# A change to a kernel

A Trainium2 kernel in raw Bass. Each change is traced through the code before it is run; then its result is given, and at the end why.

## The inputs

From the reference program:

~~~python
kernel_name = 'mk_gnn_ffn_d4_gnn_r16_c83fb4'
~~~

The reference program's inputs, by name, type and shape:

~~~text
x: float32 [3125, 256]
src: int32 [50000]
dst: int32 [50000]
edge_attr_256: float32 [50000, 256]
L0_gnn_W: float32 [256, 256]
L0_gnn_b: float32 [256]
L0_ffn_Wr: float32 [256, 8]
L0_ffn_W1s: float32 [256, 1024]
L0_ffn_b1s: float32 [1024]
L0_ffn_W2s: float32 [1024, 256]
L0_ffn_b2s: float32 [256]
L0_ffn_W1p: float32 [8, 256, 1024]
L0_ffn_b1p: float32 [8, 1024]
L0_ffn_W2p: float32 [8, 1024, 256]
L0_ffn_b2p: float32 [8, 256]
L1_gnn_W1: float32 [256, 512]
L1_gnn_b1: float32 [512]
L1_gnn_bn_gamma: float32 [512]
L1_gnn_bn_beta: float32 [512]
L1_gnn_W2: float32 [512, 256]
L1_gnn_b2: float32 [256]
L1_gnn_ln_w: float32 [256]
L1_gnn_ln_b: float32 [256]
L1_gnn_gn_w: float32 [256]
L1_gnn_gn_b: float32 [256]
L1_gnn_gn_ms: float32 [256]
L1_ffn_router_w: float32 [32, 256]
L1_ffn_router_b: float32 [32]
L1_ffn_W1: float32 [32, 256, 64]
L1_ffn_b1: float32 [32, 64]
L1_ffn_W2: float32 [32, 64, 256]
L1_ffn_b2: float32 [32, 256]
L2_gnn_W_s: float32 [256, 256]
L2_gnn_W_t: float32 [256, 256]
L2_gnn_W_attn: float32 [1, 256]
L2_gnn_W_fc: float32 [256, 256]
L2_gnn_b_fc: float32 [256]
L2_ffn_gate_w: float32 [256, 16]
L2_ffn_gate_b: float32 [16]
L2_ffn_w1: float32 [16, 256, 512]
L2_ffn_b1: float32 [16, 512]
L2_ffn_w2: float32 [16, 512, 256]
L2_ffn_b2: float32 [16, 256]
L2_ffn_gamma: float32 [256]
L2_ffn_beta: float32 [256]
L3_gnn_W: float32 [256, 256]
L3_gnn_attn_l: float32 [4, 64]
L3_gnn_attn_r: float32 [4, 64]
L3_ffn_W_fx: float32 [256, 512]
L3_ffn_b_fx: float32 [512]
L3_ffn_W_x: float32 [256, 512]
L3_ffn_b_x: float32 [512]
L3_ffn_W_slice: float32 [64, 64]
L3_ffn_b_slice: float32 [64]
L3_ffn_W_q: float32 [64, 64]
L3_ffn_W_k: float32 [64, 64]
L3_ffn_W_v: float32 [64, 64]
L3_ffn_W_out: float32 [512, 256]
L3_ffn_b_out: float32 [256]
L3_ffn_temperature: float32 [1, 8, 1, 1]
~~~

## The kernel

This version passes the check below. Parts that the changes do not touch are left out, as marked.

~~~python
from contextlib import ExitStack
import numpy as np
import concourse.bass as bass
import concourse.mybir as mybir
F32 = mybir.dt.float32
I32 = mybir.dt.int32
U32 = mybir.dt.uint32
BF16 = mybir.dt.bfloat16
F16 = mybir.dt.float16
ALU = mybir.AluOpType
ACT = mybir.ActivationFunctionType
AXX = mybir.AxisListType.X
ENG = mybir.EngineType
N = 3125
D = 256
T = 25
PT = 125
NE = 50000
EC = 391
NTE = 415
EP = 416
BIG = 1.0e30
# ... lines 23 to 27 left out
    def n(self, count):
        assert 0 < count <= self.total, (count, self.total)
        return self.sem, self.base + count * self.step
# ... lines 31 to 34 left out
    def up(self):
        self.raised += 1
        assert self.raised <= self.total, self.total
        return self.sem, self.step
# ... lines 39 to 41 left out
    def up(self, k):
        return self.marks[k % len(self.marks)].up
    def n(self, k):
        return self.marks[k % len(self.marks)].n(k // len(self.marks) + 1)
# ... lines 46 to 49 left out
    def up(self):
        self.count += 1
        return self.sem, 1
# ... lines 53 to 55 left out
class Kit:
    def __init__(self, nc, ctx, a, out):
# ... lines 58 to 62 left out
        self.bank = [ctx.enter_context(nc.psum_tensor(f"bank{i}", [128, 512], F32)) for i in range(8)]
        self.met = self.semaphore("met")
        self.own_v = Own(self.semaphore("own_v"))
        self.own_a = Own(self.semaphore("own_a"))
# ... lines 67 to 71 left out
        self.ident = self.cst[:, 0:128]
# ... lines 73 to 87 left out
        self.lane = sb("lane", [128, 1])
        self.wtD = sb("wtD", [128, EP])
        self.wtS = sb("wtS", [128, EP])
# ... lines 91 to 95 left out
        self.mv = sb("mv", [128, T * 2])
        self.sd = sb("sd", [128, T])
        self.rs = sb("rs", [128, T])
        self.wb = sb("wb", [128, D])
        self.w_size, self.g_size = 32768, 6144
        self.big = sb("big", [128, self.w_size])
# ... lines 102 to 106 left out
        self.tabB = self.dram("tabB", [N, 386 + D + 2])
# ... lines 108 to 116 left out
    def semaphore(self, name):
# ... lines 118 to 125 left out
    def g(self, cols, dt=F32):
        o = self.g_at
        self.g_at += cols
        assert self.g_at <= self.g_size, self.g_at
        x = self.small[:, o:o + cols]
        return x if dt is F32 else x.bitcast(dt)
    def mark(self, total, step=1, keep=False, kind="sig"):
        spare = self.spare[kind]
        phys = spare.pop(0) if spare and not keep else [self.semaphore(kind), 0]
        m = Mark(phys[0], phys[1], total, step)
        phys[1] += total * step
        if not keep:
            self.open.append((kind, phys))
        self.every.append(m)
        return m
    def dma(self, total=1, keep=False, kind="dma"):
        return self.mark(total, 16, keep, kind)
    def ring(self, slots, total, kind="dma", keep=False):
        return Ring([self.dma((total - r + slots - 1) // slots, keep, kind) for r in range(min(slots, total))])
# ... lines 145 to 149 left out
        at = self.loads[self.n_loads % len(self.loads)]
# ... lines 151 to 160 left out
    def xt(self, t):
        return self.X[:, t * D:(t + 1) * D]
    def values(self, etype, ap, hi):
        _, vals = self.nc.values_load_multi_w_load_instructions(
            ap, engines=(etype,), min_val=0, max_val=hi,
            skip_runtime_bounds_check_because="tile numbers are sums of comparisons, bounded by the shapes")
# ... lines 167 to 175 left out
    def __init__(self, K, etype, table, hi, length=EP):
        self.K, self.etype, self.table, self.hi, self.length = K, etype, table, hi, length
# ... lines 178 to 181 left out
def ln_tile(K, v, t, src, last=None):
# ... lines 183 to 186 left out
    def __init__(self, K, fresh=False):
        self.K = K
        self.var, self.root = (K.mark(1) if fresh else None), K.mark(1)
    def scalar(self, a):
        K = self.K
# ... lines 192 to 196 left out
        K = self.K
# ... lines 198 to 200 left out
def ln_apply(K, v, t, o, src=None):
# ... lines 202 to 205 left out
        self.K, self.n, self.C, self.TP, self.wt, self.slot, self.row = K, n, C, TP, wt, slot, row
# ... lines 207 to 212 left out
        self.totals, self.sums, self.rows = K.mark(1), K.mark(1), K.mark(1)
# ... lines 214 to 217 left out
        K, n, C, own = self.K, self.n, self.C, self.K.own_v
# ... lines 219 to 233 left out
        K, n, C, TP, own, b = self.K, self.n, self.C, self.TP, self.K.own_v, self.K.bank[7]
# ... lines 235 to 297 left out
    def tensor(self, p):
        K, n, b = self.K, self.n, self.K.bank[7]
        p.wait_ge(*self.totals.n(1))
        p.matmul(b[:, 0:n], K.tri[0:PT, :], self.tot[0:PT, 0:n], start=True, stop=True)
        p.matmul(b[:, 64:64 + n], K.ones[0:PT, :], self.tot[0:PT, 0:n], start=True, stop=True).then_inc(*self.sums.up)
class Rank:
    def __init__(self, K, oh, sc, x, al):
        self.K, self.oh, self.sc, self.x = K, oh, sc, x
# ... lines 306 to 311 left out
        self.totals, self.sums = K.mark(1, keep=True), K.mark(1, keep=True)
# ... lines 313 to 315 left out
        own = self.K.own_v
# ... lines 317 to 332 left out
    def pick(self, v, i):
# ... lines 334 to 340 left out
    def tensor(self, p):
        b = self.K.bank[7]
        p.wait_ge(*self.totals.n(1))
        p.matmul(b[:, 0:T], self.K.tri, self.tot[:, 0:T], start=True, stop=True)
        p.matmul(b[:, 64:64 + T], self.K.ones, self.tot[:, 0:T], start=True, stop=True).then_inc(*self.sums.up)
    def starts(self, v):
        own, b = self.K.own_v, self.K.bank[7]
# ... lines 348 to 370 left out
        own = self.K.own_v
# ... lines 372 to 385 left out
        K = self.K
# ... lines 387 to 393 left out
        self.K = K
# ... lines 395 to 400 left out
        self.at = K.w_at
        self.rank = Rank(K, self.oh, self.sc, self.x, W)
        self.of, self.code, self.lo, self.hi = (W(EC) for _ in range(4))
# ... lines 404 to 422 left out
        self.rows = K.mark(1)
        self.root_d, self.ready = K.mark(1), K.mark(1)
        self.normed, self.flipped, self.turned, self.product, self.stored = (K.mark(T) for _ in range(5))
# ... lines 426 to 428 left out
        K, a = self.K, self.K.a
# ... lines 430 to 441 left out
        K = self.K
# ... lines 443 to 453 left out
        K, own, r = self.K, self.K.own_v, self.rank
# ... lines 455 to 550 left out
    def tensor(self, p):
        K = self.K
        p.wait_ge(*self.t_cst)
        self.rank.tensor(p)
        windows = self.oh[:, 0:T * EC].rearrange("p (i c) -> p i c", c=EC)
        for c in range(EC):
            p.wait_ge(*self.oneh.n(c + 1))
            p.matmul(K.bank[6][0:PT, 0:T], self.ohl[c % 6][:, 0:PT], windows[:, :, c], start=(c == 0), stop=(c == EC - 1)).then_inc(*self.deg.up)
        p.wait_ge(*self.t_w)
        for e in range(self.NP):
            p.wait_ge(*self.place.n(e + 1))
            for b in range(2):
                m = p.matmul(K.bank[b][:, 0:EP], self.pl[e // 4 % 3][b][:, e % 4 * 128:e % 4 * 128 + 128], self.ptile[e % 4], start=(e == 0), stop=(e == self.NP - 1))
            m.then_inc(*self.placed.up)
            if e % 10 == 7 and e // 10 < T:
                t = e // 10
                p.wait_ge(*self.normed.n(t + 1))
                if t >= 2:
                    p.wait_ge(*self.turned.n(t - 1))
                p.transpose(K.bank[2 + t % 2][:, 0:PT], self.xn[t % 2][0:PT, 0:128], K.ident[0:PT, 0:PT])
                p.transpose(K.bank[2 + t % 2][:, 128:128 + PT], self.xn[t % 2][0:PT, 128:256], K.ident[0:PT, 0:PT]).then_inc(*self.flipped.up)
            if e % 10 == 2 and 1 <= e // 10 <= T:
                t = e // 10 - 1
                p.wait_ge(*self.turned.n(t + 1))
                if t >= 2:
                    p.wait_ge(*self.stored.n(t - 1))
                for c in range(2):
                    m = p.matmul(K.bank[4 + t % 2][0:PT, 0:D], pair(self.xT[t % 2], PT)[:, c, :], self.wmat[:, c * D:(c + 1) * D], start=(c == 0), stop=(c == 1))
                m.then_inc(*self.product.up)
    def scalar(self, a):
        K = self.K
# ... lines 582 to 598 left out
        K = self.K
# ... lines 600 to 612 left out
        self.K, self.sort = K, sort
        self.rank = Rank(K, sort.oh, sort.sc, sort.x[:, T * D:T * D + 2 * EC], K.W)
        self.ini = K.W(EP, I32)
        self.ini_s, self.preset, self.rows = K.dma(keep=True), K.mark(1, keep=True), K.mark(1, keep=True)
        self.of = K.W(EC)
    def sync(self, s):
        K = self.K
# ... lines 620 to 623 left out
        K, own, r = self.K, self.K.own_v, self.rank
# ... lines 625 to 666 left out
    def tensor(self, p, step):
        if step == 92:
            self.rank.tensor(p)
class SourceScatter:
    def __init__(self, K, sort):
        self.K, self.sort = K, sort
# ... lines 673 to 675 left out
        K = self.K
# ... lines 677 to 688 left out
class EdgeRows:
    NB = 5
    REST = 128 * EP
    def __init__(self, K, sort):
        self.K, self.sort = K, sort
# ... lines 694 to 698 left out
        self.indexed, self.cleared, self.last = K.mark(1, keep=True), K.mark(1), K.dma()
# ... lines 700 to 703 left out
    def vector(self, v):
        K, own, r = self.K, self.K.own_v, self.sort.rank
        lane, col = K.lane[:, 0:1], K.iotaT
# ... lines 707 to 731 left out
        K = self.K
# ... lines 733 to 740 left out
        K = self.K
# ... lines 742 to 747 left out
        K = self.K
# ... lines 749 to 762 left out
    def __init__(self, K, n_stores, fresh=False):
        self.K = K
# ... lines 765 to 767 left out
        self.normed, self.flipped, self.turned = K.mark(T), K.mark(T), K.mark(T)
# ... lines 769 to 773 left out
    def transpose(self, p, t):
        K = self.K
        p.wait_ge(*self.normed.n(t + 1))
        if t >= 2:
            p.wait_ge(*self.turned.n(t - 1))
        p.transpose(K.bank[t % 2][:, 0:PT], self.xn[t % 2][0:PT, 0:128], K.ident[0:PT, 0:PT])
        p.transpose(K.bank[t % 2][:, 128:128 + PT], self.xn[t % 2][0:PT, 128:256], K.ident[0:PT, 0:PT]).then_inc(*self.flipped.up)
# ... lines 781 to 795 left out
class EdgeSum:
    RG, RO, LAG = 8, 4, 3
    def __init__(self, K, acc, edge_rows=None, beside=None):
        self.K, self.acc, self.edge_rows, self.beside = K, acc, edge_rows, beside
# ... lines 800 to 802 left out
        self.oneh, self.summed, self.added = K.mark(NTE), K.mark(NTE), K.mark(NTE)
# ... lines 804 to 808 left out
        K = self.K
# ... lines 810 to 821 left out
    def vector(self, v):
        K, acc = self.K, self.acc
        at = Offsets(K, ENG.DVE, K.wiD, 24 * 256)
        for i in range(1, NTE + self.LAG):
# ... lines 826 to 835 left out
            if i >= self.LAG:
                k = i - self.LAG
                rows = acc[0:PT, bass.ds(at.at(k), D)]
# ... lines 839 to 851 left out
    def tensor(self, p):
        for k in range(NTE):
            p.wait_ge(*self.oneh.n(k + 1))
            if self.edge_rows:
                p.wait_ge(*self.message.n(k + 1))
            else:
                p.wait_ge(*self.got.n(k))
            if k >= 4:
                p.wait_ge(*self.added.n(k - 3))
            p.matmul(self.K.bank[k % 4][0:PT, 0:D], self.oh[k % self.RO][:, 0:PT], self.gb[k % self.RG], start=True, stop=True).then_inc(*self.summed.up)
            if self.beside:
                self.beside.tensor(p, k)
class L0Out:
    def __init__(self, K, acc, t_b):
        self.K, self.acc, self.t_b = K, acc, t_b
        self.scaled, self.joined, self.counted, self.known = (K.mark(T) for _ in range(4))
    def vector(self, v):
        K = self.K
# ... lines 870 to 887 left out
class Moe:
    def __init__(self, K, layer, E, top, F, NT, key, router, rbias, ecols, shared=False, post=None, side=None):
        self.K, self.layer, self.E, self.top, self.F, self.NT, self.ecols, self.shared = K, layer, E, top, F, NT, ecols, shared
# ... lines 891 to 894 left out
        K.w_at, K.g_at = 0, 0
# ... lines 896 to 917 left out
        kept = K.w_at, K.g_at
# ... lines 919 to 931 left out
        self.normed, self.flipped, self.turned = K.mark(T), K.mark(T), K.mark(T)
# ... lines 933 to 951 left out
        K.g_at = kept[1]
# ... lines 953 to 967 left out
        K.w_at, K.g_at = (0 if top == 2 else kept[0]), kept[1]
# ... lines 969 to 973 left out
        self.shift, self.back = g(T), g(T)
# ... lines 975 to 989 left out
        K, a, E = self.K, self.K.a, self.E
# ... lines 991 to 1008 left out
        K = self.K
# ... lines 1010 to 1019 left out
        K, own = self.K, self.K.own_v
# ... lines 1021 to 1027 left out
        K, E, n = self.K, self.E, hi - lo
# ... lines 1029 to 1042 left out
        K, b = self.K, self.K.bank[t % 4]
# ... lines 1044 to 1049 left out
        K, E = self.K, self.E
# ... lines 1051 to 1064 left out
        K = self.K
# ... lines 1066 to 1079 left out
        K, own, top = self.K, self.K.own_v, self.top
# ... lines 1081 to 1091 left out
        K, own = self.K, self.K.own_v
# ... lines 1093 to 1100 left out
        own, wA, wB = self.K.own_v, self.wA[0:PT, :], self.wB[0:PT, :]
# ... lines 1102 to 1108 left out
        K, pf, kf = self.K, self.group.pf, self.group.kf
# ... lines 1110 to 1121 left out
        own, tmpf = self.K.own_v, self.tmpf
# ... lines 1123 to 1128 left out
        own = self.K.own_v
# ... lines 1130 to 1145 left out
        K, a, E = self.K, self.K.a, self.E
# ... lines 1147 to 1169 left out
        K, own = self.K, self.K.own_v
# ... lines 1171 to 1184 left out
        K, own = self.K, self.K.own_v
# ... lines 1186 to 1194 left out
        own = self.K.own_v
# ... lines 1196 to 1217 left out
        K, E = self.K, self.E
# ... lines 1219 to 1224 left out
        K, b = self.K, self.K.bank[0]
# ... lines 1226 to 1298 left out
        K = self.K
# ... lines 1300 to 1318 left out
        K, NT, nh, hc, nch = self.K, self.NT, self.nh, self.hc, self.nch
        at = Offsets(K, ENG.DVE, self.wi2, (self.E - 1) * nch, 64)
# ... lines 1321 to 1336 left out
        K, own, E = self.K, self.K.own_v, self.E
# ... lines 1338 to 1351 left out
        K, NT, nh, nch, hc, F = self.K, self.NT, self.nh, self.nch, self.hc, self.F
        at = Offsets(K, ENG.PE, self.wiB, (self.E - 1) * self.w2, 64)
# ... lines 1354 to 1391 left out
        K, NT, nh, hc = self.K, self.NT, self.nh, self.hc
        at = Offsets(K, ENG.Activation, self.wi1, (self.E - 1) * self.ecols, 64)
# ... lines 1394 to 1422 left out
        K = self.K
# ... lines 1424 to 1433 left out
        K = self.K
# ... lines 1435 to 1439 left out
    def combine_vector(self, v):
        K, own, top = self.K, self.K.own_v, self.top
# ... lines 1442 to 1444 left out
        for i in range(2, T + 2):
            if i >= 2:
                t = i - 2
                tp = self.tmp[t % 2][0:PT, :]
                bias = K.bank[2 + t % 2][0:PT, 0:D]
# ... lines 1450 to 1472 left out
        K, own = self.K, self.K.own_v
# ... lines 1474 to 1480 left out
        K = self.K
# ... lines 1482 to 1489 left out
        K, own = self.K, self.K.own_v
# ... lines 1491 to 1528 left out
    def combine_scalar(self, a):
        K, E = self.K, self.E
        for t in range(T):
# ... lines 1532 to 1535 left out
            if self.layer == 2:
                if t == 0:
                    a.wait_ge(*self.c_first.n(1))
                a.activation(self.ycol[0:PT, t * D:(t + 1) * D], K.xt(t), ACT.Identity, scale=K.rs[0:PT, t:t + 1],
                             bias=self.shift[0:PT, t:t + 1]).then_inc(*self.c_base.up)
# ... lines 1541 to 1608 left out
    def tensor(self, p):
        if self.shared:
            self.fused_tensor(p)
        else:
            self.scores_tensor(p)
            self.K.meet(p, "p")
            self.group_tensor(p)
        self.K.meet(p, "p")
        self.expert_tensor(p)
        self.K.meet(p, "p")
        self.combine_tensor(p)
        self.K.meet(p, "p")
# ... lines 1621 to 1845 left out
DL = D + 1
DP = 386
class L2Project(Project):
# ... lines 1849 to 1912 left out
    def vector(self, v):
# ... lines 1914 to 1926 left out
        for i in range(T + 6):
# ... lines 1928 to 1936 left out
            if 3 <= i < T + 3:
# ... lines 1938 to 1942 left out
                v.scalar_tensor_tensor(out=self.jk2[0:PT, :], in0=o[:, 0:D], scalar=0.2, in1=self.wat[0:PT, :], op0=ALU.mult, op1=ALU.mult,
                                       accum_out=o[:, D:DL]).then_inc(*self.score.up)
# ... lines 1945 to 1980 left out
    def tensor(self, p):
        p.wait_ge(*self.t_s)
        p.wait_ge(*self.t_t)
        for i in range(T + 1):
            if i >= 1:
                t = i - 1
                p.wait_ge(*self.turned.n(t + 1))
                if t >= 2:
                    p.wait_ge(*self.stored.n(2 * (t - 1)))
                self.multiply(p, t, self.mats, D)
            if i < T:
                self.transpose(p, i)
def split_sum(K, p, z, ohT, tab, at, row, identB):
    rows = row.bitcast(BF16)
# ... lines 1995 to 1999 left out
class LocRows:
    NB, P = 4, 104
# ... lines 2002 to 2005 left out
    def tensor(self, p):
        K = self.K
        for b in range(self.NB):
            for c, (loc, table) in enumerate(self.pieces):
                m = p.transpose(K.bank[4 + b][0:self.P, 128 * c:128 * c + 128], loc[:, self.P * b:self.P * (b + 1)], K.ident)
        m.then_inc(*self.flipped.up)
# ... lines 2012 to 2016 left out
    def sync(self, s):
        rows = self.row[0:self.P, :].rearrange("p (b c e) -> p b c e", b=self.NB, c=self.n)
        s.wait_ge(*self.turned.all)
        for c, (loc, table) in enumerate(self.pieces):
            s.dma_start(table.rearrange("(b p) e -> p b e", p=self.P), rows[:, :, c, :]).then_inc(*self.kept.up)
        s.wait_ge(*self.kept.all)
class Flipped:
    G = 8
# ... lines 2025 to 2030 left out
    def sync(self, s, g):
        if g >= 2:
            s.wait_ge(*self.made.n(g - 1))
        row = self.table[g * self.G:(g + 1) * self.G, :].rearrange("k e -> (k e)")
        s.dma_start(self.row[g % 2], row.unsqueeze(0).broadcast_to([128, self.G * 128])).then_inc(*self.row_in.up(g))
    def vector(self, v, g):
        v.wait_ge(*self.row_in.n(g))
        v.tensor_scalar(self.ohT[g % 2], self.row[g % 2], self.K.lane[:, 0:1], None, ALU.is_equal).then_inc(*self.made.up)
# ... lines 2039 to 2044 left out
class FlippedF:
    G, BUFS = 8, 4
# ... lines 2047 to 2052 left out
    def sync(self, s, g):
        if g >= 2:
            s.wait_ge(*self.made.n(g - 1))
        row = self.table[g * self.G:(g + 1) * self.G, :].rearrange("k e -> (k e)")
        s.dma_start(self.row[g % 2], row.unsqueeze(0).broadcast_to([128, self.G * 128])).then_inc(*self.row_in.up(g))
    def vector(self, v, g):
        v.wait_ge(*self.row_in.n(g))
        v.tensor_scalar(self.ohT[g % self.BUFS], self.row[g % 2], self.K.lane[:, 0:1], None, ALU.is_equal).then_inc(*self.made.up)
# ... lines 2061 to 2066 left out
class L2Max:
    NZ, NF, RB, RD, LF, LR, LE = 4, 4, 16, 4, 2, 3, 4
    def __init__(self, K, proj):
# ... lines 2070 to 2073 left out
        self.jk = [g(D) for _ in range(2)]
# ... lines 2075 to 2079 left out
        self.got = K.ring(self.RB, NTE, "gather")
        self.z = K.mark(NP)
        self.score, self.expo = K.mark(NTE), K.mark(NTE)
        self.line, self.whole, self.spread, self.field, self.top, self.low = (K.mark(NG) for _ in range(6))
    def size(self, g):
        return min(4, NTE - 4 * g)
    def rows(self, k, n=1):
# ... lines 2087 to 2091 left out
    def gpsimd(self, g):
        K = self.K
        for k in range(NTE):
# ... lines 2095 to 2097 left out
            g.indirect_dma_start(out=self.rows(k)[:, 0, :], out_offset=None, in_=K.tabT, in_offset=row_index(K.idxS, k)).then_inc(*self.got.up(k))
    def highest(self, v, g):
        v.wait_ge(*self.field.n(g + 1))
        v.tensor_reduce(self.pr.TM[0:PT, 4 * g:4 * g + self.size(g)],
                        self.K.bank[self.NZ + g % self.NF][0:PT, 0:128 * self.size(g)].rearrange("p (t e) -> p t e", e=128), AXX, ALU.max).then_inc(*self.top.up)
    def lowered(self, v, g):
        at = slice(4 * g, 4 * g + self.size(g))
        v.wait_ge(*self.top.n(g + 1))
        v.tensor_scalar(self.pr.NM[0:PT, at], self.pr.TM[0:PT, at], -1.0, None, ALU.mult).then_inc(*self.low.up)
    def vector(self, v):
# ... lines 2108 to 2110 left out
        for k in range(NTE):
# ... lines 2112 to 2114 left out
            v.scalar_tensor_tensor(out=self.jk[k % 2], in0=K.bank[k // 2 % self.NZ][:, k % 2 * D:(k % 2 + 1) * D], scalar=0.0, in1=pr.wat8,
                                   op0=ALU.max, op1=ALU.mult, accum_out=pr.Ecol[:, k:k + 1]).then_inc(*self.score.up)
            if k % 4 == 3 or k == NTE - 1:
                g = k // 4
                n = self.size(g)
# ... lines 2120 to 2128 left out
                v.tensor_tensor(self.dg[g % self.RD][:, 0:n * 128].rearrange("p (t e) -> p t e", e=128), K.ident.unsqueeze(1).broadcast_to([128, n, 128]),
                                pr.Ecol[:, four].unsqueeze(2).broadcast_to([128, n, 128]), ALU.mult).then_inc(*self.spread.up)
                if g >= self.LR:
                    self.lowered(v, g - self.LR)
# ... lines 2133 to 2137 left out
        for g in range(NG - self.LR, NG):
            self.highest(v, g)
            self.lowered(v, g)
    def scalar(self, a):
        K, pr = self.K, self.pr
        self.locs.scalar(a)
        for g in range(NG + self.LE):
            if g < NG:
                n = self.size(g)
                for k in range(4 * g, 4 * g + n):
                    a.wait_ge(*self.got.n(k))
                a.activation(self.lin[:, 4 * g:4 * g + n], self.rows(4 * g, n)[:, :, D], ACT.Copy).then_inc(*self.line.up)
            if g >= self.LE:
                f = g - self.LE
                a.wait_ge(*self.low.n(f + 1))
                for i in range(self.size(f)):
                    j = 4 * f + i
                    if j >= 2:
                        a.wait_ge(*self.expo.n(j - 1))
                    a.activation(self.ek[j % 2][0:PT, :], K.bank[self.NZ + f % self.NF][0:PT, 128 * i:128 * i + 128], ACT.Exp, bias=pr.NM[0:PT, j:j + 1],
                                 accum_out=pr.TS[0:PT, j:j + 1]).then_inc(*self.expo.up)
    def lay(self, p, g):
        K, n = self.K, self.size(g) * 128
        b = K.bank[self.NZ + g % self.NF]
        if g >= self.NF:
            p.wait_ge(*self.expo.n(4 * (g - self.NF) + 4))
        p.matmul(b[0:PT, 0:n], self.pr.outside[:, 0:PT], self.flip.halves(4 * g, self.size(g)), start=True, stop=False)
        p.wait_ge(*self.spread.n(g + 1))
        p.matmul(b[0:PT, 0:n], K.ones[:, 0:PT], self.dg[g % self.RD][:, 0:n], start=False, stop=True).then_inc(*self.field.up)
    def tensor(self, p):
        K, pr, flip = self.K, self.pr, self.flip
        at = Offsets(K, ENG.PE, pr.wi2[0], 24 * D)
        self.locs.tensor(p)
        p.wait_ge(*self.locs.turned.all)
        for q in range(NP):
            k, n = 2 * q, min(2, NTE - 2 * q)
            z = K.bank[q % self.NZ]
            offs = [at.at(k + i) for i in range(n)]
            p.wait_ge(*flip.ready(k))
            for i in range(n):
                p.wait_ge(*self.got.n(k + i))
            if q >= self.NZ:
                p.wait_ge(*self.score.n(2 * (q - self.NZ) + 2))
            p.matmul(z[:, 0:n * D].rearrange("p (t d) -> p t d", d=D), K.ident, self.rows(k, n)[:, :, 0:D], start=True, stop=False)
            for i in range(n):
                m = p.matmul(z[:, i * D:(i + 1) * D], flip.at(k + i)[0:PT, :], pr.ps[0:PT, bass.ds(offs[i], D)], start=False, stop=(i == n - 1))
            m.then_inc(*self.z.up)
            if (q % 2 == 1 or q == NP - 1) and q // 2 >= self.LF:
                self.lay(p, q // 2 - self.LF)
# ... lines 2187 to 2268 stand in the diff
        self.K, self.pr = K, proj
        g = K.g
        K.w_at, K.g_at = proj.w_end, 0
        free, width = K.big[:, 0:T * D + 1328], DP + D + 2
        self.gb = [free[:, i * width:(i + 1) * width] for i in range(self.RB)]
        self.oh = [g(128) for _ in range(self.RO)]
        self.oh2 = [g(128) for _ in range(self.RO)]
        self.sc = [g(4) for _ in range(4)]
        self.jk = g(D)
        self.flip = Flipped(K, K.rowsD, g)
        self.got = K.ring(self.RB, NTE, "gather")
        (self.oneh, self.z, self.scored, self.score, self.expo, self.weighted,
         self.summed, self.added) = (K.mark(NTE) for _ in range(8))
# ... lines 2282 to 2284 left out
    def gpsimd(self, g):
        K = self.K
        for k in range(NTE):
            if k >= self.RB:
                g.wait_ge(*self.summed.n(k - self.RB + 1))
            g.indirect_dma_start(out=self.gb[k % self.RB], out_offset=None, in_=K.tabB, in_offset=row_index(K.idxD, k)).then_inc(*self.got.up(k))
    def vector(self, v):
# ... lines 2292 to 2295 left out
        for k in range(NTE + LS):
            if k < NTE:
                if k >= self.RO:
                    v.wait_ge(*self.weighted.n(k - self.RO + 1))
                v.tensor_scalar(self.oh[k % self.RO][:, 0:PT], K.iota[:, 0:PT], K.locD[:, k:k + 1], None, ALU.is_equal).then_inc(*self.oneh.up)
                s = self.sc[k % 4]
                v.wait_ge(*self.z.n(k + 1))
                if k >= 4:
                    v.wait_ge(*self.expo.n(k - 3))
                if k:
                    v.wait_ge(*self.scored.n(k))
                v.scalar_tensor_tensor(out=self.jk, in0=K.bank[k % 4][:, 0:D], scalar=0.0, in1=pr.wat8, op0=ALU.max, op1=ALU.mult,
                                       accum_out=s[:, 0:1]).then_inc(*self.scored.up)
            if k >= LS:
                j = k - LS
                rows = pr.acc[0:PT, bass.ds(at.at(j), D)]
                v.wait_ge(*self.summed.n(j + 1))
                if j:
                    v.wait_ge(*self.added.n(j))
                v.tensor_tensor(rows, rows, K.bank[4 + j % 4][0:PT, 0:D], ALU.add).then_inc(*self.added.up)
            if k < NTE:
                v.wait_ge(*self.scored.n(k + 1))
                v.tensor_scalar(s[:, 1:2], K.bank[k % 4][:, D:DL], s[:, 0:1], self.gb[k % self.RB][:, DP + D + 1:DP + D + 2],
# ... lines 2319 to 2322 left out
    def scalar(self, a):
        K = self.K
        for k in range(NTE):
            s = self.sc[k % 4]
            a.wait_ge(*self.score.n(k + 1))
            a.activation(s[:, 2:3], s[:, 1:2], ACT.Exp, bias=self.gb[k % self.RB][:, DP + D:DP + D + 1]).then_inc(*self.expo.up)
            a.wait_ge(*self.oneh.n(k + 1))
            if k >= self.RO:
                a.wait_ge(*self.summed.n(k - self.RO + 1))
            a.wait_ge(*self.expo.n(k + 1))
            a.activation(self.oh2[k % self.RO][:, 0:PT], self.oh[k % self.RO][:, 0:PT], ACT.Copy, scale=s[:, 2:3]).then_inc(*self.weighted.up)
    def tensor(self, p):
        K, pr, LS, flip = self.K, self.pr, self.LS, self.flip
        at = Offsets(K, ENG.PE, pr.wi2[1], 24 * 2 * DP)
        for k in range(NTE + LS):
            if k < NTE:
                off = at.at(k)
                p.wait_ge(*flip.ready(k))
                p.wait_ge(*self.got.n(k))
                if k >= 4:
                    p.wait_ge(*self.score.n(k - 3))
                split_sum(K, p, K.bank[k % 4], flip.at(k), pr.pt, off, self.gb[k % self.RB][:, 0:DP], pr.identB).then_inc(*self.z.up)
            if k >= LS:
                j = k - LS
                p.wait_ge(*self.weighted.n(j + 1))
                if j >= 4:
                    p.wait_ge(*self.added.n(j - 3))
                p.matmul(K.bank[4 + j % 4][0:PT, 0:D], self.oh2[j % self.RO][:, 0:PT], self.gb[j % self.RB][:, DP:DP + D], start=True, stop=True).then_inc(*self.summed.up)
class L2Out:
    def __init__(self, K, proj):
# ... lines 2353 to 2358 left out
        self.flipped, self.turned, self.product, self.out = (K.mark(T) for _ in range(4))
# ... lines 2360 to 2364 left out
    def gpsimd(self, g):
        K = self.K
        g.wait_ge(*self.t_b)
        for t in range(T):
            g.tensor_tensor(K.xt(t), K.xt(t), K.wb[0:PT, :], ALU.add).then_inc(*self.biased.up)
    def vector(self, v):
        K = self.K
        for i in range(T + 3):
            if i < T:
                self.add(v, i)
            if 1 <= i < T + 1:
                t = i - 1
                v.wait_ge(*self.out.n(t + 1))
                v.bn_stats(K.st[0:PT, 6 * t:6 * t + 6], K.xt(t)).then_inc(*self.counted.up)
            if 2 <= i < T + 2:
                t = i - 2
                v.wait_ge(*self.counted.n(t + 1))
                v.bn_aggr(K.mv[0:PT, 2 * t:2 * t + 2], K.st[0:PT, 6 * t:6 * t + 6]).then_inc(*self.known.up)
        v.wait_ge(*self.known.all)
    def add(self, v, t):
# ... lines 2385 to 2387 left out
        v.tensor_tensor(K.xt(t), K.xt(t), K.bank[2 + t % 4][0:PT, 0:D], ALU.add).then_inc(*self.out.up)
    def flip(self, p, t):
        K, acc = self.K, self.pr.acc
        if t >= 2:
            p.wait_ge(*self.turned.n(t - 1))
        p.transpose(K.bank[t % 2][:, 0:PT], acc[0:PT, t * D:t * D + 128], K.ident[0:PT, 0:PT])
        p.transpose(K.bank[t % 2][:, 128:128 + PT], acc[0:PT, t * D + 128:t * D + 256], K.ident[0:PT, 0:PT]).then_inc(*self.flipped.up)
    def tensor(self, p):
        K = self.K
        self.flip(p, 0)
        self.flip(p, 1)
        p.wait_ge(*self.t_f)
        for t in range(T):
            p.wait_ge(*self.turned.n(t + 1))
            if t >= 4:
                p.wait_ge(*self.out.n(t - 3))
            for c in range(2):
                m = p.matmul(K.bank[2 + t % 4][0:PT, 0:D], pair(self.xT[t % 2], PT)[:, c, :], self.mf[:, c * D:(c + 1) * D], start=(c == 0), stop=(c == 1))
            m.then_inc(*self.product.up)
            if t + 2 < T:
                self.flip(p, t + 2)
    def scalar(self, a):
        for t in range(T):
            a.wait_ge(*self.flipped.n(t + 1))
            if t >= 2:
                a.wait_ge(*self.product.n(t - 1))
            a.activation(pair(self.xT[t % 2], PT), pair(self.K.bank[t % 2], PT), ACT.Copy).then_inc(*self.turned.up)
AW = D + 4
# ... lines 2416 to 2479 left out
    def tensor(self, p):
        K = self.K
        p.wait_ge(*self.t_wn)
        p.wait_ge(*self.t_at)
        for dc in range(2):
            for oc in range(2):
                m = p.matmul(K.bank[6][:, 8 * dc:8 * dc + 8], self.wn[:, oc * D + dc * 128:oc * D + dc * 128 + 128],
                             self.bd[:, 8 * oc:8 * oc + 8], start=(oc == 0), stop=(oc == 1))
        m.then_inc(*self.attn.up)
        p.wait_ge(*self.joined.n(1))
        for i in range(T + 1):
            if i < T:
                self.transpose(p, i)
            if i >= 1:
                t = i - 1
                p.wait_ge(*self.turned.n(t + 1))
                if t >= 2:
                    p.wait_ge(*self.stored.n(t - 1))
                self.multiply(p, t, [self.ml], WA)
class L3Max:
    RG, RD, BANKS, AHEAD, BUFS = 16, 12, 8, 12, 3
# ... lines 2501 to 2522 left out
    def places(self, s, q):
        if q >= 2:
            s.wait_ge(*self.made.n(q - 1))
        row = self.K.rowsD[q * 8:(q + 1) * 8, :].rearrange("k e -> (k e)")
# ... lines 2527 to 2581 left out
    def tensor(self, p):
        K, pr = self.K, self.pr
        for k in range(NTE):
            b = K.bank[k % self.BANKS][0:PT, :]
            inside = self.ohT[k // 8 % self.BUFS][:, k % 8 * 128:k % 8 * 128 + 128]
            p.wait_ge(*self.made.n(k // 8 + 1))
            if k >= self.BANKS:
                p.wait_ge(*self.top.n(k - self.BANKS + 1))
            p.matmul(b.rearrange("p (h e) -> p h e", h=4), pr.outside[:, 0:PT], inside.unsqueeze(1).broadcast_to([128, 4, 128]), start=True, stop=False)
            p.wait_ge(*self.spread.n(k + 1))
            p.wait_ge(*self.half.n(k + 1))
            p.matmul(b, K.ones[:, 0:PT], self.dg[k % self.RD], start=False, stop=True).then_inc(*self.field.up)
# ... lines 2594 to 2614 left out
class L3Sum:
    GB, RO, RG, BUFS, LAG = 8, 24, 28, 4, 18
# ... lines 2617 to 2631 left out
    def places(self, s, q):
        if q >= 4:
            s.wait_ge(*self.made.n(q - 3))
        row = self.K.rowsD[q * 8:(q + 1) * 8, :].rearrange("k e -> (k e)")
# ... lines 2636 to 2653 left out
    def gpsimd(self, g):
        for k in range(NTE):
            rows = self.gb[k % self.RG][:, 0:D].rearrange("p (h c) -> p h c", h=4)
# ... lines 2657 to 2659 left out
    def vector(self, v):
# ... lines 2661 to 2663 left out
        for i in range(NTE + self.LAG + 2):
# ... lines 2665 to 2691 left out
            if i >= self.LAG + 2:
                k = i - self.LAG - 2
                rows = pr.acc[0:PT, bass.ds(at.at(k), AW)]
# ... lines 2695 to 2718 left out
    def tensor(self, p):
        K, pr, GB = self.K, self.pr, self.GB
        at = Offsets(K, ENG.PE, pr.wi8, 24 * 24)
        for i in range(NTE + self.LAG):
            if i < NTE:
                p.wait_ge(*self.made.n(i // 8 + 1))
                if i >= 2:
                    p.wait_ge(*self.turned.n(i - 1))
                p.matmul(K.bank[i % 2][:, 0:PT], self.inside(i), pr.identB[0:PT, 0:PT], start=True, stop=True).then_inc(*self.back.up)
            if 1 <= i <= NTE:
                k = i - 1
                gi = k // GB
                off = at.at(k)
                if gi >= 2 and k % GB == 0:
                    p.wait_ge(*self.taken.n(gi - 1))
                p.matmul(K.bank[2 + gi % 2][:, 24 * (k % GB):24 * (k % GB) + 24], self.inside(k),
                         pr.am3[0:PT, bass.ds(off, 24)], start=True, stop=True).then_inc(*self.picked.up)
            if i >= self.LAG:
                k = i - self.LAG
                p.wait_ge(*self.weighted.n(k + 1))
                p.wait_ge(*self.joined.n(k + 1))
                p.wait_ge(*self.turned.n(k + 1))
                if k >= 4:
                    p.wait_ge(*self.added.n(k - 3))
                p.matmul(K.bank[4 + k % 4][0:PT, 0:AW], self.oh[k % self.RO][:, 0:PT], self.gb[k % self.RG], start=True, stop=True).then_inc(*self.summed.up)
# ... lines 2744 to 2794 left out
class Slices:
# ... lines 2796 to 2956 left out
    def vector(self, v):
# ... lines 2958 to 3015 left out
        for q in range(4):
# ... lines 3017 to 3019 left out
            v.reciprocal(nr[:, q:q + 1], nr[:, q:q + 1]).then_inc(*own.up)
# ... lines 3021 to 3040 left out
        v.tensor_tensor(atv, atv, m8.unsqueeze(2).broadcast_to([64, 8, 64]), ALU.subtract).then_inc(*self.ready.up)
# ... lines 3042 to 3044 left out
        v.reciprocal(s8, s8).then_inc(*own.up)
# ... lines 3046 to 3056 left out
        for t in range(T):
            v.tensor_tensor(K.xt(t), K.xt(t), K.wb[0:PT, :], ALU.add).then_inc(*own.up)
            v.wait_ge(*own.all)
            v.wait_ge(*self.w_out.n(t + 1))
            v.tensor_tensor(K.xt(t), K.xt(t), K.bank[4 + t % 2][0:PT, 0:D], ALU.add).then_inc(*self.done.up)
def build(nc, a, out):
    ctx = ExitStack()
    with ctx:
# ... lines 3065 to 3088 left out
        l2_comb = L2Combine(K, l2)
# ... lines 3090 to 3108 left out
        def _(v):
# ... lines 3110 to 3124 left out
            l2_comb.vector(v)
# ... lines 3126 to 3143 left out
        def _(a):
# ... lines 3145 to 3157 left out
            l2_comb.scalar(a)
# ... lines 3159 to 3175 left out
        def _(p):
            sort.tensor(p)
            K.meet(p, "p")
            l0_sum.tensor(p)
            K.meet(p, "p")
            m0.tensor(p)
            l1_sum.tensor(p)
            K.meet(p, "p")
            l1_mlp.tensor(p)
            K.meet(p, "p")
            m1.tensor(p)
            l2.tensor(p)
# ... lines 3188 to 3193 stand in the diff
            l2_out.tensor(p)
            K.meet(p, "p")
            m2.tensor(p)
            l3.tensor(p)
            K.meet(p, "p")
            l3_max.tensor(p)
            K.meet(p, "p")
            K.meet(p, "p")
            l3_sum.tensor(p)
            K.meet(p, "p")
            K.meet(p, "p")
            l3_ffn.tensor(p)
        @block.gpsimd
        def _(g):
# ... lines 3208 to 3224 left out
            l2_comb.gpsimd(g)
# ... lines 3226 to 3241 left out
        def _(s):
# ... lines 3243 to 3261 left out
            l2_comb.sync(s)
# ... lines 3263 to 3280 left out
def layouts(i):
# ... lines 3282 to 3285 left out
    def rows(m):
        return c(m.reshape(-1, 128, m.shape[-1]).transpose(1, 0, 2).reshape(128, -1))
    def bc(v):
        return c(np.broadcast_to(v.reshape(1, -1), (128, v.size)))
# ... lines 3290 to 3311 left out
    return {
# ... lines 3313 to 3316 left out
        "lane": np.arange(128, dtype=np.float32).reshape(128, 1),
        "L0_W": rows(f["L0_gnn_W"].T), "L0_b": bc(f["L0_gnn_b"]),
        "L0_w": experts(f["L0_ffn_W1p"], f["L0_ffn_W2p"]), "L0_ws": experts(f["L0_ffn_W1s"][None], f["L0_ffn_W2s"][None]),
        "L0_b1": b1(f["L0_ffn_b1p"]), "L0_b2": f["L0_ffn_b2p"], "L0_b1s": b1(f["L0_ffn_b1s"][None]), "L0_b2s": bc(f["L0_ffn_b2s"]),
        "L0_wr": rows(f["L0_ffn_Wr"]), "L0_br": np.zeros((PT, 8), np.float32),
        "L1_w1": rows(f["L1_gnn_W1"]), "L1_w2": rows(f["L1_gnn_W2"]), "L1_vec": c(np.concatenate(vec, 1)),
        "L1f_w": experts(f["L1_ffn_W1"], f["L1_ffn_W2"]), "L1f_b1": b1(f["L1_ffn_b1"]), "L1f_b2": f["L1_ffn_b2"],
        "L1f_wr": rows(f["L1_ffn_router_w"].T), "L1f_br": bc(f["L1_ffn_router_b"])[:PT],
# ... lines 3325 to 3348 left out
~~~

## The check

Each version is built for the chip and then run in the instruction-level simulator with its race detector on. The run must end, and the outputs must be finite and agree with the reference within bounds. A version can fail by a data race, a semaphore race, a deadlock, NaN or inf, wrong values, a read of memory that it has not written, or a refusal by the build. The simulator fills memory that was never written with NaN and refuses most reads of bytes that still belong to an earlier tile.

## Change 1, to the kernel above

~~~diff
--- before.py
+++ after.py
@@ -2187,82 +2187,133 @@
         for g in range(NG - self.LF, NG):
             self.lay(p, g)
 class L2Combine:
+    NB, P, WR = 4, 104, D + 2
     def __init__(self, K, proj):
         self.K, self.pr = K, proj
         g = K.g
         K.w_at, K.g_at = proj.w_end, 0
-        self.pen = [g(EP) for _ in range(4)]
-        self.ex = [g(EP) for _ in range(3)]
-        self.jk = g(EP)
-        self.row = [g(D + 2) for _ in range(4)]
+        self.flag, self.reset, self.run, self.of, self.last = g(EP), g(EP), g(EP), g(EP), g(EP)
+        self.less, self.ex = g(EP), g(EP)
+        self.pick, self.runT, self.exT = g(self.NB * 2 * T), g(self.NB * 128), g(self.NB * 128)
+        self.M, self.MT = g(32), g(128)
         self.scale, self.shift = g(32), g(32)
-        self.maxes, self.expo, self.sums = K.mark(T), K.mark(T), K.mark(T)
-        self.scales, self.filled = K.mark(T), K.mark(T)
+        self.rows = K.big[:, 0:T * self.WR].rearrange("p (t c) -> p t c", c=self.WR)
+        self.flagged, self.marked, self.turned, self.picks = K.mark(1), K.mark(1), K.mark(1), K.mark(1)
+        self.ran, self.flipped, self.back_a, self.back_v = K.mark(1), K.mark(1), K.mark(1), K.mark(1)
+        self.most, self.kept, self.wide = K.mark(1), K.mark(1), K.mark(1)
+        self.lowered, self.expo, self.weighed = K.mark(1), K.mark(1), K.mark(1)
+        self.flipped2, self.back_a2, self.back_v2, self.summed = K.mark(1), K.mark(1), K.mark(1), K.mark(1)
+        self.scaled, self.filled_a, self.filled_v = K.mark(1), K.mark(10), K.mark(15)
         self.cleared = K.mark(1)
-        self.out = K.ring(4, T)
+        self.out = K.dma(5)
+    def size(self, b):
+        return min(self.P, NTE - b * self.P)
     def gpsimd(self, g):
+        K = self.K
+        g.tensor_scalar(self.of[0:T, 0:NTE], K.wtS[0:T, 0:NTE], K.lane[0:T, 0:1], None, ALU.is_equal).then_inc(*self.marked.up)
         g.memset(self.pr.acc[0:PT, :], 0.0).then_inc(*self.cleared.up)
         g.wait_ge(*self.cleared.n(1))
     def vector(self, v):
-        K, pr, own = self.K, self.pr, self.K.own_v
-        for i in range(T + 4):
-            if i < T:
-                if i >= 4:
-                    v.wait_ge(*self.expo.n(i - 3))
-                v.tensor_scalar(self.pen[i % 4][0:PT, 0:NTE], K.wtS[0:PT, 0:NTE], float(i), -BIG, ALU.not_equal, ALU.mult).then_inc(*own.up)
-            if 4 <= i:
-                t = i - 4
-                v.wait_ge(*self.sums.n(t + 1))
-                v.reciprocal(pr.rden[0:PT, t:t + 1], pr.Sw[0:PT, t:t + 1]).then_inc(*own.up)
-            if 1 <= i <= T:
-                t = i - 1
-                pen = self.pen[t % 4][0:PT, 0:NTE]
-                v.wait_ge(*own.all)
-                v.tensor_tensor_reduce(out=pen, in0=pr.TM[0:PT, 0:NTE], in1=pen, scale=1.0, scalar=-4.0 * BIG, op0=ALU.add, op1=ALU.max,
-                                       accum_out=pr.Mw[0:PT, t:t + 1]).then_inc(*own.up)
-            if 4 <= i:
-                t = i - 4
-                v.wait_ge(*own.all)
-                v.tensor_tensor(self.scale[0:PT, t:t + 1], pr.rden[0:PT, t:t + 1], K.rs[0:PT, t:t + 1], ALU.mult).then_inc(*own.up)
-            if 1 <= i <= T:
-                t = i - 1
-                v.wait_ge(*own.all)
-                v.tensor_scalar(pr.nMw[0:PT, t:t + 1], pr.Mw[0:PT, t:t + 1], -1.0, None, ALU.mult).then_inc(*self.maxes.up)
-            if 4 <= i:
-                t = i - 4
-                v.wait_ge(*own.all)
-                v.scalar_tensor_tensor(out=self.shift[0:PT, t:t + 1], in0=K.mv[0:PT, 2 * t:2 * t + 1], scalar=-1.0, in1=self.scale[0:PT, t:t + 1],
-                                       op0=ALU.mult, op1=ALU.mult).then_inc(*self.scales.up)
-            if 3 <= i < T + 3:
-                t = i - 3
-                v.wait_ge(*self.expo.n(t + 1))
-                if t:
-                    v.wait_ge(*self.sums.n(t))
-                v.tensor_tensor_reduce(out=self.jk[0:PT, 0:NTE], in0=self.ex[t % 3][0:PT, 0:NTE], in1=pr.TS[0:PT, 0:NTE], scale=1.0, scalar=1e-30,
-                                       op0=ALU.mult, op1=ALU.add, accum_out=pr.Sw[0:PT, t:t + 1]).then_inc(*self.sums.up)
+        K, pr, own, w = self.K, self.pr, self.K.own_v, 128 * self.NB // 2
+        TM, TS = pr.TM[0:PT, 0:NTE], pr.TS[0:PT, 0:NTE]
+        v.memset(self.flag, 1.0).then_inc(*own.up)
+        v.wait_ge(*own.all)
+        v.tensor_tensor(self.flag[:, 1:NTE], K.wtS[:, 1:NTE], K.wtS[:, 0:NTE - 1], ALU.not_equal).then_inc(*self.flagged.up)
+        v.wait_ge(*self.flagged.n(1))
+        v.tensor_scalar(self.reset, self.flag, -4.0 * BIG, None, ALU.mult).then_inc(*own.up)
+        v.wait_ge(*own.all)
+        v.tensor_tensor_scan(out=self.run[0:PT, 0:NTE], data0=self.reset[0:PT, 0:NTE], data1=TM, initial=-4.0 * BIG,
+                             op0=ALU.add, op1=ALU.max).then_inc(*self.ran.up)
+        v.wait_ge(*self.marked.n(1))
+        v.tensor_tensor(self.last[0:T, 0:NTE], self.of[0:T, 0:NTE], self.flag[0:T, 1:NTE + 1], ALU.mult).then_inc(*self.turned.up)
+        v.wait_ge(*self.flipped.n(1))
+        v.tensor_copy(self.runT[0:self.P, 0:w], K.bank[1][0:self.P, 0:w]).then_inc(*self.back_v.up)
+        v.wait_ge(*self.most.n(1))
+        v.tensor_copy(self.MT[0:T, 0:PT], K.bank[3][0:T, 0:PT]).then_inc(*self.kept.up)
+        v.wait_ge(*self.wide.n(1))
+        v.tensor_tensor(self.less[0:PT, 0:NTE], TM, K.bank[4][0:PT, 0:NTE], ALU.subtract).then_inc(*self.lowered.up)
+        v.wait_ge(*self.expo.n(1))
+        v.tensor_tensor(self.ex[0:PT, 0:NTE], self.ex[0:PT, 0:NTE], TS, ALU.mult).then_inc(*self.weighed.up)
+        v.wait_ge(*self.flipped2.n(1))
+        v.tensor_copy(self.exT[0:self.P, 0:w], K.bank[5][0:self.P, 0:w]).then_inc(*self.back_v2.up)
+        v.wait_ge(*self.summed.n(1))
+        v.tensor_scalar(pr.Sw[0:PT, 0:T], K.bank[6][0:PT, 0:T], 1e-30, None, ALU.add).then_inc(*own.up)
+        v.wait_ge(*own.all)
+        v.reciprocal(pr.rden[0:PT, 0:T], pr.Sw[0:PT, 0:T]).then_inc(*own.up)
+        v.wait_ge(*own.all)
+        v.tensor_tensor(self.scale[0:PT, 0:T], pr.rden[0:PT, 0:T], K.rs[0:PT, 0:T], ALU.mult).then_inc(*own.up)
+        v.wait_ge(*own.all)
+        v.scalar_tensor_tensor(out=self.shift[0:PT, 0:T], in0=K.mv[0:PT, :].rearrange("p (t c) -> p t c", c=2)[:, 0:T, 0], scalar=-1.0,
+                               in1=self.scale[0:PT, 0:T], op0=ALU.mult, op1=ALU.mult).then_inc(*self.scaled.up)
+        v.wait_ge(*self.scaled.n(1))
+        for t in range(T):
+            if t % 5 % 2 == 0:
+                v.tensor_scalar(self.rows[0:PT, t, 0:D], K.xt(t), self.scale[0:PT, t:t + 1], self.shift[0:PT, t:t + 1],
+                                ALU.mult, ALU.add).then_inc(*self.filled_v.up)
     def scalar(self, a):
-        K, pr = self.K, self.pr
-        for i in range(T + 4):
-            if i < T:
-                a.wait_ge(*self.maxes.n(i + 1))
-                if i >= 3:
-                    a.wait_ge(*self.sums.n(i - 2))
-                a.activation(self.ex[i % 3][0:PT, 0:NTE], self.pen[i % 4][0:PT, 0:NTE], ACT.Exp, bias=pr.nMw[0:PT, i:i + 1]).then_inc(*self.expo.up)
-            if 4 <= i:
-                t = i - 4
-                row = self.row[t % 4][0:PT, :]
-                if t >= 4:
-                    a.wait_ge(*self.out.n(t - 4))
-                a.activation(row[:, D:D + 1], pr.nMw[0:PT, t:t + 1], ACT.Copy)
-                a.activation(row[:, D + 1:D + 2], pr.Mw[0:PT, t:t + 1], ACT.Copy)
-                a.wait_ge(*self.scales.n(t + 1))
-                a.activation(row[:, 0:D], K.xt(t), ACT.Identity, scale=self.scale[0:PT, t:t + 1], bias=self.shift[0:PT, t:t + 1]).then_inc(*self.filled.up)
+        K, pr, w = self.K, self.pr, 128 * self.NB // 2
+        a.wait_ge(*self.picks.n(1))
+        a.activation(self.pick[0:self.P, :], K.bank[0][0:self.P, 0:self.NB * 2 * T], ACT.Copy).then_inc(*K.own_a.up)
+        a.wait_ge(*self.flipped.n(1))
+        a.wait_ge(*K.own_a.all)
+        a.activation(self.runT[0:self.P, w:2 * w], K.bank[1][0:self.P, w:2 * w], ACT.Copy).then_inc(*self.back_a.up)
+        a.wait_ge(*self.most.n(1))
+        a.activation(self.rows[0:PT, :, D], K.bank[2][0:PT, 0:T], ACT.Copy, scale=-1.0).then_inc(*K.own_a.up)
+        a.activation(self.rows[0:PT, :, D + 1], K.bank[2][0:PT, 0:T], ACT.Copy).then_inc(*K.own_a.up)
+        a.wait_ge(*self.lowered.n(1))
+        a.activation(self.ex[0:PT, 0:NTE], self.less[0:PT, 0:NTE], ACT.Exp).then_inc(*self.expo.up)
+        a.wait_ge(*self.flipped2.n(1))
+        a.activation(self.exT[0:self.P, w:2 * w], K.bank[5][0:self.P, w:2 * w], ACT.Copy).then_inc(*self.back_a2.up)
+        a.wait_ge(*self.scaled.n(1))
+        a.wait_ge(*K.own_a.all)
+        for t in range(T):
+            if t % 5 % 2:
+                a.activation(self.rows[0:PT, t, 0:D], K.xt(t), ACT.Identity, scale=self.scale[0:PT, t:t + 1],
+                             bias=self.shift[0:PT, t:t + 1]).then_inc(*self.filled_a.up)
+    def tensor(self, p):
+        K, P = self.K, self.P
+        p.wait_ge(*self.marked.n(1))
+        p.wait_ge(*self.turned.n(1))
+        for b in range(self.NB):
+            n, at = self.size(b), b * 2 * T
+            p.transpose(K.bank[0][0:n, at:at + T], self.of[0:T, b * P:b * P + n], K.ident[0:T, 0:T])
+            m = p.transpose(K.bank[0][0:n, at + T:at + 2 * T], self.last[0:T, b * P:b * P + n], K.ident[0:T, 0:T])
+        m.then_inc(*self.picks.up)
+        p.wait_ge(*self.ran.n(1))
+        for b in range(self.NB):
+            n = self.size(b)
+            m = p.transpose(K.bank[1][0:n, 128 * b:128 * b + PT], self.run[0:PT, b * P:b * P + n], K.ident[0:PT, 0:PT])
+        m.then_inc(*self.flipped.up)
+        p.wait_ge(*self.back_a.n(1))
+        p.wait_ge(*self.back_v.n(1))
+        for b in range(self.NB):
+            n, at = self.size(b), b * 2 * T + T
+            p.matmul(K.bank[3][0:T, 0:PT], self.pick[0:n, at:at + T], self.runT[0:n, 128 * b:128 * b + PT], start=(b == 0), stop=(b == self.NB - 1))
+        for b in range(self.NB):
+            n, at = self.size(b), b * 2 * T + T
+            m = p.matmul(K.bank[2][0:PT, 0:T], self.runT[0:n, 128 * b:128 * b + PT], self.pick[0:n, at:at + T], start=(b == 0), stop=(b == self.NB - 1))
+        m.then_inc(*self.most.up)
+        p.wait_ge(*self.kept.n(1))
+        p.matmul(K.bank[4][0:PT, 0:NTE], self.MT[0:T, 0:PT], self.of[0:T, 0:NTE], start=True, stop=True).then_inc(*self.wide.up)
+        p.wait_ge(*self.weighed.n(1))
+        for b in range(self.NB):
+            n = self.size(b)
+            m = p.transpose(K.bank[5][0:n, 128 * b:128 * b + PT], self.ex[0:PT, b * P:b * P + n], K.ident[0:PT, 0:PT])
+        m.then_inc(*self.flipped2.up)
+        p.wait_ge(*self.back_a2.n(1))
+        p.wait_ge(*self.back_v2.n(1))
+        for b in range(self.NB):
+            n, at = self.size(b), b * 2 * T
+            m = p.matmul(K.bank[6][0:PT, 0:T], self.exT[0:n, 128 * b:128 * b + PT], self.pick[0:n, at:at + T], start=(b == 0), stop=(b == self.NB - 1))
+        m.then_inc(*self.summed.up)
     def sync(self, s):
-        for t in range(T):
-            s.wait_ge(*self.filled.n(t + 1))
-            s.dma_start(self.K.tabB[t * PT:(t + 1) * PT, DP:DP + D + 2], self.row[t % 4][0:PT, :]).then_inc(*self.out.up(t))
-        for t in range(T - 4, T):
-            s.wait_ge(*self.out.n(t))
+        K = self.K
+        for q in range(5):
+            s.wait_ge(*self.filled_a.n(2 * q + 2))
+            s.wait_ge(*self.filled_v.n(3 * q + 3))
+            s.dma_start(K.tabB.rearrange("(t p) d -> p t d", p=PT)[:, 5 * q:5 * q + 5, DP:DP + D + 2],
+                        self.rows[0:PT, 5 * q:5 * q + 5, :]).then_inc(*self.out.up)
+        s.wait_ge(*self.out.all)
 class L2Sum:
     RB, LS, RO = 12, 4, 5
     def __init__(self, K, proj):
@@ -3188,6 +3239,7 @@
             K.meet(p, "p")
             l2_max.tensor(p)
             K.meet(p, "p")
+            l2_comb.tensor(p)
             K.meet(p, "p")
             l2_sum.tensor(p)
             K.meet(p, "p")
~~~

### Trace

1. The diff in order.
   - `L2Combine.__init__`: drops `pen`, `jk` and `row`, and adds seven `EP`-wide buffers, `pick`, `runT`, `exT`, `M` and `MT`. `rows` lies over `K.big[:, 0:6450]`. There are 22 marks, and `out` becomes `K.dma(5)`.
   - `gpsimd`: adds the one-hot `of[0:25, 0:415]` before the memset of `acc`.
   - `vector`: replaces the window loops with flags, a scan, `last`, half copies, a subtraction, a product, a reciprocal, and 15 row fills.
   - `scalar`: copies `pick` and half of `runT` and `exT`, writes columns D and D+1, runs one Exp, and makes 10 row fills.
   - `tensor`: new, on banks 0 to 6.
   - `sync`: five stores of five tiles each in place of 25. `build` adds `l2_comb.tensor(p)` between the two meets.

2. Space in `g`: 7·416 = 2912, `pick` 200, `runT` and `exT` 1024, `M` and `MT` 160, `scale` and `shift` 64. The total is 4360 of 6144 columns, so the assert holds.

3. Does the scan compute a maximum per window? `flag` is 1 everywhere after the memset, then `flag[1:415]` is `wtS[k] != wtS[k-1]`. `flag[0]` and `flag[415]` stay 1. At a window start the state becomes max(state − 4e30, TM), which is TM; the first trip has −8e30 against TM. Inside a window `reset` is −0, so the state is max(state, TM). The smallest sum near −8e30 is finite in fp32. `last[k] = of[k]·flag[k+1]`, for k = 414 reading `flag[415]` = 1, marks each window's last column. This needs equal window numbers to be adjacent, which sorted tiles give; the lines that fill `wtS` are left out.

4. Does `wtS[:, 1:NTE]` read rows that were never written? The old code read `[0:PT]` and the new one reads 128 rows of `wtS`. Its producer is left out. `Rank.tensor` forms its results with `K.ones` and `K.tri` on all 128 rows, which points to full rows. No printed line shows a gap.

5. Transposes and matmuls. `size(b)` is 104, 104, 104, 103, in all 415. For b=0 the picks go to bank 0 columns 0:25 and 25:50, for b=3 to 150:175 and 175:200. `run` goes to bank 1 columns 0:125 up to 384:509. Bank 4 takes 415 columns, under 512. In bank 3 the group [25,125] contracts 104 or 103 rows with `start` only at b=0, and bank 2 holds its own group, so no open group loses its written bits. Operands agree: `MT[0:25,0:125]` with `of[0:25,0:415]` gives [125,415].

6. Do the PSUM copies meet unwritten bytes? They read 104 rows and 256 columns a half, so they cover columns 125:128 of each block and row 103 of block 3. `L2Max.tensor` wrote banks 0 to 3 on 128 rows and 512 columns (`n*D` = 512), and `lay` wrote banks 4 to 7 on 125 rows and 512 columns. Those extra bytes are finite old data. The later matmuls use only `0:n` and `+PT`. This closes.

7. Does the vector engine share a bank with the scalar engine? After `flipped.n(1)`, DVE reads `bank[1][0:104, 0:256]` while ACT reads `bank[1][0:104, 256:512]`; bank 5 repeats it after `flipped2`. The Trainium skill's PSUM page says that colliding reads of one bank and quadrant by two engines raise an error on the chip, disjoint columns included. So a real hazard is present on the chip. The check here is the simulator's race detector. Both accesses are reads, over disjoint bytes, and PE writes neither bank before `back_a` and `back_v`. By the bytes nothing conflicts; whether the detector counts two readers of a bank is not settled by the printed lines. This remains the main risk.

8. Other bank orders. `most` is on the last bank 2 matmul, and bank 3 was issued before it; the TensorE page says that matmuls complete in program order, so DVE may read bank 3. ACT reads bank 2 meanwhile, another bank. PE then writes bank 4 after `kept`, bank 5 after `weighed`, and bank 6 after both second copies. Bank 0 is read by ACT while PE writes bank 1.

9. Does PE read `pick` too early? The copy increments `own_a`. ACT waits `K.own_a.all` before the `runT` copy that raises `back_a`, and PE waits for `back_a`. The order is closed through that chain. `runT` has both halves covered. `ex` passes ACT, then DVE in place behind `expo`, then PE behind `weighed`.

10. Cycle check. gpsimd raises `marked` unconditionally; DVE gives `ran`, `turned`; PE gives `picks`, `flipped`; ACT and DVE give `back_a` and `back_v`; PE gives `most`; DVE `kept`; PE `wide`; DVE `lowered`; ACT `expo`; DVE `weighed`; PE `flipped2`; both copies; PE `summed`; DVE `scaled`. ACT's wait on `lowered` comes after its copies of bank 2, which need only `most`. No wait points back.

11. Values. The product with one 1 and zeros selects one finite maximum. For a row with no edge the value near −1e30 must come back unchanged for TM − M to be 0; a one-hot fp32 sum keeps it. Where M is the window maximum the difference is at most 0, so Exp cannot overflow. The seed 1e-30 is still added. Column D gets −M and D+1 gets M, as `L2Sum` reads at `DP+D` and `DP+D+1`.

12. Same-engine reads on DVE: `flag`, `reset`, `Sw`, `rden`, `scale` and `shift` each have a wait on `own.all`, `flagged` or `scaled` before use. The scalar fills wait on `scaled`.

13. Stores. t%5 in {1,3} goes to ACT, two per group; {0,2,4} to DVE, three. At q=0 the waits are 2 and 3, at q=2 they are 6 and 9, at q=4 they are 10 and 15, the totals. The D and D+1 writes precede through `own_a.all`. Source and target are both [125,5,258]. Only the full count of `out` is waited on, so sharing one semaphore is sound.

14. Is `K.big[0:6450]` free? `L2Sum` lays its ring over 0:7728 (12·644), with `pt`, `acc` and `wat8` live. `TM`, `TS`, `Sw` and `rden` are used here but not there; their places are left out. `ps` is dead after `L2Max`. No printed overlap exists.

15. Weighing: counts, order and arithmetic close. The riskiest access is the paired DVE and ACT read of banks 1 and 5; for the byte detector it closes because both only read, disjoint halves, with PE held by `back_a`/`back_v`. The hidden placement in `K.big` comes second. The forecast is a pass, with a bank conflict as the likeliest alternative.

Verdict before the run: it passes the check (chance of passing: 66 in 100).

### Result

The version failed with a data race.

~~~text
PsumBankConflict: PSUM bank conflict (core 0): Activation READ(bank1) and the earlier DVE READ(bank1) both use PSUM bank 1, partitions 0-31, and nothing orders them: the earlier instruction is DVE instruction #5857 and engine Activation is only synchronized with DVE instructions through #5856.
Prior Instruction I-20113 : DVE TensorCopy wait:S[sig_27]>=619 out=[dt.float32@small_set+3112:[[6144, 104], [1, 256]]] in=[dt.float32@bank1_set:[[512, 104], [1, 256]]]  update:S[sig_29]++1
Current Instruction I-48925 : ACT Activation wait:S[own_a_3]>=1 out=[dt.float32@small_set+3368:[[6144, 104], [1, 256]]] in=[dt.float32@bank1_set+256:[[512, 104], [1, 256]], 0, 1, 0] func=ActivationFunctionType.Copy  update:S[sig_28]++1
~~~

## Trying a fix

Step 7 found this fault: DVE #5857 is the `back_v` copy of `bank[1][0:104, 0:256]`, while ACT's copy from +256 knows DVE only through #5856. ACT must wait for `back_v`, and for `back_v2` at bank 5; neither raise needs ACT's matching copy, so no cycle arises.

~~~diff
--- before.py
+++ after.py
@@ -2257,4 +2257,5 @@
         a.wait_ge(*self.flipped.n(1))
         a.wait_ge(*K.own_a.all)
+        a.wait_ge(*self.back_v.n(1))
         a.activation(self.runT[0:self.P, w:2 * w], K.bank[1][0:self.P, w:2 * w], ACT.Copy).then_inc(*self.back_a.up)
         a.wait_ge(*self.most.n(1))
@@ -2264,4 +2265,5 @@
         a.activation(self.ex[0:PT, 0:NTE], self.less[0:PT, 0:NTE], ACT.Exp).then_inc(*self.expo.up)
         a.wait_ge(*self.flipped2.n(1))
+        a.wait_ge(*self.back_v2.n(1))
         a.activation(self.exT[0:self.P, w:2 * w], K.bank[5][0:self.P, w:2 * w], ACT.Copy).then_inc(*self.back_a2.up)
         a.wait_ge(*self.scaled.n(1))
~~~

Each ACT copy now follows the DVE copy of the same bank, so banks 1 and 5 have one reader at a time. No total or column changes, and DVE reaches `back_v` and `back_v2` without the later ACT copies. The DVE read of bank 3 and the ACT reads of bank 2 stay apart. The remaining risk is hidden: `rows` over `K.big[:, 0:6450]` rests on left-out placements, and later values were not yet checked. Chance of passing: 84 in 100.

The patched version passed the check.

The pass confirms both waits together for the simulator; the patched version was not run on a chip. The message named bank 1 alone, so the wait on `back_v2` was tested only with the other. The patch cures the fault and keeps the split copies, but the DVE and ACT halves of each bank no longer overlap. DVE waiting for `back_a` and `back_a2` would also order them without a cycle.

## Why change 1 failed

Two engines may not use one PSUM bank in the same 32-partition quadrant at once, two reads and disjoint columns included. The rule comes from the Trainium skill's PSUM page, and the race detector applies it to a pair that nothing orders. Before the change no line of `L2Combine` touched PSUM. On a chip the harm comes when the reads overlap: the page reports status 1004 and mostly wrong data for colliding readers.

The trace in hindsight. Step 7 found the exact pair and the page's rule, then wrote "By the bytes nothing conflicts; whether the detector counts two readers of a bank is not settled by the printed lines". It left the detector's unit open, and the forecast of a pass then leaned on bytes without support. With a rule that counts banks and quadrants in hand, the pair should have decided the forecast.

Step 15 turns that open question into an assumption: "it closes because both only read, disjoint halves, with PE held by `back_a`/`back_v`". Holding PE does not order ACT against DVE.

Step 4 rests on an inference about `wtS` rows, which the pass of the patched version bears out only for the simulator. Step 1 says that seven `EP`-wide buffers are added. Six are new; `ex` was there before as three buffers and is now one. The column sum of 4360 in step 2 holds. No second fault showed.

To carry over. When a PSUM evacuation is split between VectorE and ScalarE, check that the halves lie in different banks (or quadrants) or that a wait orders the two reads; disjoint columns of one bank do not suffice.
